# Two-layer cross-attention transformer with adapter feed-forward and quantized gated feed-forward

A Trainium2 kernel in Tile, and a series of changes to it. Each change is traced through the code, then its result is given.

The kernel runs two layers over eight 128-token blocks held in two halves of four: dense cross-attention with an adapter feed-forward, then grouped-query attention with a quantized gated feed-forward. Most large products go to TensorE as split F32R operands, a high part and a residual, accumulated in PSUM; ScalarE and VectorE evacuate, and with GpSimd they normalize and split. Keys, values and zero-corrected integer weights are staged in DRAM tiles, and the second attention is a software pipeline of six stages per unit. The last feed-forward walks fourteen chunks in `ORDER`, runs the down projection `LAG` = 3 steps behind, and sums into `acc`; chunks 0 to 2 have their first half computed early, in `early`. The framework derives semaphore waits from tile accesses and slot releases, and VectorE keeps its written order in the closing manual block.

## The inputs

The reference program's inputs, by name, type and shape:

~~~text
x: float32 [8, 128, 512]
ctx_4096: float32 [8, 128, 512]
mask_1x1xSxS2_ff0: float32 [1, 1, 128, 128]
L0_xattn_Wq: float32 [512, 512]
L0_xattn_bq: float32 [512]
L0_xattn_Wk: float32 [512, 512]
L0_xattn_bk: float32 [512]
L0_ffn_W: float32 [512, 512]
L0_ffn_b: float32 [512]
L0_ffn_A: float32 [64, 512]
L0_ffn_B: float32 [512, 64]
L0_ffn_gate_w: float32 [4, 512]
L0_ffn_gate_b: float32 [4]
L1_xattn_q_proj_w: float32 [4096, 512]
L1_xattn_k_proj_w: float32 [1024, 512]
L1_xattn_v_proj_w: float32 [1024, 512]
L1_xattn_o_proj_w: float32 [512, 4096]
L1_xattn_q_norm_w: float32 [128]
L1_xattn_k_norm_w: float32 [128]
L1_ffn_gate_w: int32 [512, 1792]
L1_ffn_gate_z: int32 [4, 1792]
L1_ffn_gate_s: float32 [4, 1792]
L1_ffn_up_w: int32 [512, 1792]
L1_ffn_up_z: int32 [4, 1792]
L1_ffn_up_s: float32 [4, 1792]
L1_ffn_down_w: int32 [1792, 512]
L1_ffn_down_z: int32 [14, 512]
L1_ffn_down_s: float32 [14, 512]
~~~

## The kernel

This version passes the check below.

~~~python
import math
from contextlib import ExitStack, nullcontext
import concourse.bass as bass
import concourse.tile as tile
from concourse import mybir
from concourse.masks import make_identity
from concourse._compat import with_exitstack
F32 = mybir.dt.float32
F32R = mybir.dt.float32r
I32 = mybir.dt.int32
AF = mybir.ActivationFunctionType
ALU = mybir.AluOpType
AX = mybir.AxisListType
PSUM = bass.MemoryType.PSUM
P = 128
D = 512
KT = D // P
NB = 8
HB = 4
TOK = HB * P
NG = 8
NREP = 4
HD = 128
IC = 1792
NI = IC // P
LN_EPS = 1e-5
RMS_EPS = 1e-5
def f32(ap):
    return ap.bitcast(F32)
@with_exitstack
def tile_layers(ctx: ExitStack, tc: tile.TileContext, t, out: bass.AP):
    nc = tc.nc
    def pool(stack, name, bufs, space=None):
        kw = {"space": space} if space is not None else {}
        return stack.enter_context(tc.tile_pool(name=name, bufs=bufs, reuse_waits="tile", **kw))
    const = pool(ctx, "const", 1)
    stage = pool(ctx, "stage", 3)
    small = pool(ctx, "small", 3)
    big = pool(ctx, "big", 2)
    dram = ctx.enter_context(tc.tile_pool(name="dram", bufs=1, space=bass.MemoryType.DRAM))
    ident = const.tile([P, P], F32, name="ident")
    make_identity(nc, ident)
    nhalf = const.tile([P, 16], F32, name="nhalf")
    nc.vector.memset(nhalf, -0.5)
    def split_pool(h, lo, src):
        nc.gpsimd.tensor_scalar(h, src, 1.0, 1.0, ALU.mult, ALU.mult)
        nc.gpsimd.tensor_tensor(lo, src, f32(h), ALU.subtract)
    def split_fast(h, lo, src):
        nc.scalar.copy(h, src)
        nc.vector.tensor_tensor(lo, src, f32(h), ALU.subtract)
    def load_split(dram_ap, h, lo, split, n=D):
        s = stage.tile([P, D], F32, name="wstage")
        nc.sync.dma_start(s[:, :n], dram_ap)
        split(h, lo, s[:, :n])
    def mm3(o, ah, al, bh, bl, start, stop):
        nc.tensor.matmul(o, ah, bl, start=start, stop=False)
        nc.tensor.matmul(o, ah, bh, start=False, stop=False)
        nc.tensor.matmul(o, al, bh, start=False, stop=stop)
    def layernorm_x(x):
        st = small.tile([P, 6], F32, name="bnst")
        nc.vector.bn_stats(st, x)
        mv = small.tile([P, 2], F32, name="mv")
        nc.vector.bn_aggr(mv, st)
        rstd = small.tile([P, 1], F32, name="rstd")
        nc.gpsimd.tensor_scalar(rstd, mv[:, 1:2], 1.0, LN_EPS, ALU.mult, ALU.add)
        nc.gpsimd.tensor_tensor(rstd, rstd, nhalf[:, 0:1], ALU.pow)
        xn = stage.tile([P, D], F32, name="xn", bufs=2)
        nc.vector.tensor_scalar(xn, x, mv[:, 0:1], rstd, ALU.subtract, ALU.mult)
        return xn
    def layernorm_t(xn, nh, nl, cols, ps_tr, extra=None, tag="tr"):
        tp = ps_tr.tile([P, KT, P], F32, name=tag)
        for k in range(KT):
            nc.tensor.transpose(tp[:, k, :], xn[:, k * P : (k + 1) * P], ident)
        nc.scalar.copy(nh[:, :, cols], tp)
        nc.vector.tensor_tensor(nl[:, :, cols], tp, f32(nh[:, :, cols]), ALU.subtract)
        if extra is not None:
            nc.scalar.copy(extra[:, :, cols], tp)
    def layernorm_T(hf, ps_tr, extra=None):
        nh = big.tile([P, KT, TOK], F32R, name="xnT_h")
        nl = big.tile([P, KT, TOK], F32R, name="xnT_l")
        for b in range(HB):
            layernorm_t(layernorm_x(xs[hf][:, b, :]), nh, nl, slice(b * P, (b + 1) * P), ps_tr, extra)
        return nh, nl
    xs = [const.tile([P, HB, D], F32, name=f"xs{hf}") for hf in range(2)]
    s0 = ctx.enter_context(ExitStack())
    cpool = pool(s0, "cpool", 1)
    kvp = pool(s0, "kvp", 2)
    w0 = pool(s0, "w0", 1)
    l0 = pool(s0, "l0", 1)
    cTh = [cpool.tile([P, KT, TOK], F32R, name=f"cT_h{hf}") for hf in range(2)]
    cTl = [cpool.tile([P, KT, TOK], F32R, name=f"cT_l{hf}") for hf in range(2)]
    def load_ctxT(hf, split):
        for k in range(KT):
            load_split(
                t["ctxT"][k * P : (k + 1) * P, hf * TOK : (hf + 1) * TOK],
                cTh[hf][:, k, :], cTl[hf][:, k, :], split,
            )
    ps_mm = pool(s0, "ps_mm", 2, PSUM)
    ps_tr = pool(s0, "ps_tr", 2, PSUM)
    ps_s = pool(s0, "ps_s", 1, PSUM)
    ps_kv = pool(s0, "ps_kv", 3, PSUM)
    wts = {}
    def tile_w0(nm):
        wts[nm] = tuple(
            w0.tile([P, KT, D], F32R, name=("wq0_" if nm == "WqT" else "wkf0_") + p) for p in "hl"
        )
    tile_w0("WqT")
    tile_w0("WkT")
    def load_w0(nm, split):
        h, lo = wts[nm]
        for k in range(KT):
            load_split(t[nm][k * P : (k + 1) * P, :], h[:, k, :], lo[:, k, :], split)
    bq_sb = w0.tile([P, KT], F32, name="bq_sb")
    bk_sb = w0.tile([P, KT], F32, name="bk_sb")
    b0 = w0.tile([P, D], F32, name="b0")
    gb = w0.tile([P, 4], F32, name="gb")
    ag = w0.tile([P, KT, P], F32, name="ag")
    bTh, bTl = (w0.tile([P, D], F32R, name=f"bT_{p}") for p in "hl")
    nc.vector.memset(ag[:, :, 68:128], 0.0)
    scale0 = 1.0 / math.sqrt(D)
    def proj_T(w, src, bias, dst):
        for j in range(KT):
            ps = ps_mm.tile([P, TOK], F32, name="mm")
            cols = slice(j * P, (j + 1) * P)
            for k in range(KT):
                mm3(
                    ps, w[0][:, k, cols], w[1][:, k, cols], src[0][:, k, :], src[1][:, k, :],
                    k == 0, k == KT - 1,
                )
            nc.scalar.activation(dst[:, j, :], ps, AF.Identity, bias=bias[:, j : j + 1])
    def layer0(hf):
        xt = xs[hf]
        xn = layernorm_T(hf, ps_tr)
        kT = l0.tile([P, KT, TOK], F32, name="k0T", bufs=2)
        proj_T(wts["WkT"], (cTh[hf], cTl[hf]), bk_sb, kT)
        yield
        qT = l0.tile([P, KT, TOK], F32, name="qx", bufs=2)
        proj_T(wts["WqT"], xn, bq_sb, qT)
        yield
        sp = ps_s.tile([P, HB, P], F32, name="s")
        for b in range(HB):
            cols = slice(b * P, (b + 1) * P)
            for j in range(KT):
                nc.tensor.matmul(
                    sp[:, b, :], qT[:, j, cols], kT[:, j, cols], start=(j == 0), stop=(j == KT - 1)
                )
        nm = small.tile([P, HB], F32, name="nm")
        nc.vector.tensor_reduce(nm, sp, AX.X, ALU.max, negate=True)
        nms = l0.tile([P, HB], F32, name="nms")
        nc.vector.tensor_scalar(nms, nm, scale0, None, ALU.mult)
        pr = l0.tile([P, HB, P], F32, name="p0")
        sm = small.tile([P, HB], F32, name="sm")
        for b in range(HB):
            nc.scalar.activation(
                pr[:, b, :], sp[:, b, :], AF.Exp, bias=nms[:, b : b + 1], scale=scale0,
                accum_out=sm[:, b : b + 1],
            )
        rs = small.tile([P, HB], F32, name="rs")
        nc.vector.reciprocal(rs, sm)
        yield
        tp = ps_tr.tile([P, HB, P], F32, name="tr")
        for b in range(HB):
            nc.tensor.transpose(tp[:, b, :], pr[:, b, :], ident)
        pTh = l0.tile([P, HB, P], F32R, name="p0T")
        pTl = l0.tile([P, HB, P], F32, name="p0").bitcast(F32R)
        nc.scalar.copy(pTh, tp)
        nc.vector.tensor_tensor(pTl, tp, f32(pTh), ALU.subtract)
        for b in range(HB):
            ch, cl = (l0.tile([P, D], F32R, name=f"cn_{p}", bufs=1) for p in "hl")
            load_split(t["ctx"][hf * HB + b], ch, cl, split_pool)
            ps = ps_mm.tile([P, D], F32, name="mm")
            mm3(ps, pTh[:, b, :], pTl[:, b, :], ch, cl, True, True)
            nc.vector.scalar_tensor_tensor(
                xt[:, b, :], ps, rs[:, b : b + 1], xt[:, b, :], ALU.mult, ALU.add
            )
        yield
        xf = l0.tile([P, KT, TOK], F32, name="qx", bufs=2)
        nh, nl = layernorm_T(hf, ps_tr, xf)
        for b in range(HB):
            nc.gpsimd.tensor_tensor(xt[:, b, :], xt[:, b, :], b0, ALU.add)
        yield
        agp = ps_s.tile([P, HB, P], F32, name="s")
        for b in range(HB):
            cols = slice(b * P, (b + 1) * P)
            for k in range(KT):
                nc.tensor.matmul(
                    agp[:, b, :], xf[:, k, cols], ag[:, k, :], start=(k == 0), stop=(k == KT - 1)
                )
        gs = l0.tile([P, HB, 4], F32, name="gs")
        nc.vector.tensor_tensor(
            gs, agp[:, :, 64:68], gb.unsqueeze(1).to_broadcast([P, HB, 4]), ALU.add
        )
        gm = l0.tile([P, HB], F32, name="gm")
        nc.vector.tensor_reduce(gm, gs, AX.X, ALU.max)
        ge = l0.tile([P, HB, 4], F32, name="ge")
        nc.vector.tensor_tensor(ge, gs, gm.unsqueeze(2).to_broadcast([P, HB, 4]), ALU.subtract)
        nc.scalar.activation(ge, ge, AF.Exp)
        gsum = l0.tile([P, HB], F32, name="gsum")
        nc.vector.tensor_reduce(gsum, ge, AX.X, ALU.add)
        nc.vector.reciprocal(gsum, gsum)
        nc.vector.tensor_tensor(ge, ge, gsum.unsqueeze(2).to_broadcast([P, HB, 4]), ALU.mult)
        top = l0.tile([P, HB], F32, name="top")
        nc.vector.tensor_reduce(top, ge, AX.X, ALU.max)
        rtop = l0.tile([P, HB], F32, name="rtop")
        nc.vector.reciprocal(rtop, top)
        fac = l0.tile([P, HB, 4], F32, name="fac")
        nc.vector.tensor_tensor(fac[:, :, 0], top, rtop, ALU.mult)
        hi = l0.tile([P, HB, 4], F32, name="ghi")
        lo_ = l0.tile([P, HB, 4], F32, name="glo")
        nc.vector.tensor_copy(hi[:, :, 3], gs[:, :, 3])
        nc.vector.tensor_tensor(hi[:, :, 2], gs[:, :, 2], gs[:, :, 3], ALU.max)
        nc.vector.tensor_tensor(hi[:, :, 1], gs[:, :, 1], hi[:, :, 2], ALU.max)
        nc.vector.tensor_copy(lo_[:, :, 1], gs[:, :, 0])
        nc.vector.tensor_tensor(lo_[:, :, 2], gs[:, :, 1], lo_[:, :, 1], ALU.max)
        nc.vector.tensor_tensor(lo_[:, :, 3], gs[:, :, 2], lo_[:, :, 2], ALU.max)
        nc.vector.tensor_tensor(fac[:, :, 1:4], hi[:, :, 1:4], lo_[:, :, 1:4], ALU.is_gt)
        nc.vector.tensor_tensor(
            fac[:, :, 1:4], fac[:, :, 1:4], fac[:, :, 0:1].to_broadcast([P, HB, 3]), ALU.mult
        )
        hm = l0.tile([P, HB, P], F32, name="p0")
        for j, (a, z) in enumerate(((0, 8), (8, 16), (16, 32), (32, 64))):
            nc.vector.tensor_tensor(
                hm[:, :, 64 + a : 64 + z], agp[:, :, a:z], fac[:, :, j : j + 1].to_broadcast([P, HB, z - a]),
                ALU.mult,
            )
        nc.scalar.copy(hm[:, :, 0:64].bitcast(F32R), hm[:, :, 64:128])
        nc.vector.tensor_tensor(
            hm[:, :, 64:128].bitcast(F32R), hm[:, :, 64:128], hm[:, :, 0:64], ALU.subtract
        )
        yield
        tp = ps_tr.tile([P, HB, P], F32, name="tr")
        for b in range(HB):
            nc.tensor.transpose(tp[:, b, :], hm[:, b, :], ident)
        hmT = l0.tile([P, HB, P], F32R, name="p0T")
        nc.scalar.copy(hmT, tp)
        wh, wl = wts["WT"]
        for b in range(HB):
            cols = slice(b * P, (b + 1) * P)
            ps = ps_mm.tile([P, D], F32, name="mm")
            for k in range(KT):
                mm3(ps, nh[:, k, cols], nl[:, k, cols], wh[:, k, :], wl[:, k, :], k == 0, False)
            nc.tensor.matmul(ps, hmT[:, b, :], bTl, start=False, stop=False)
            nc.tensor.matmul(ps, hmT[:, b, :], bTh, start=False, stop=True)
            nc.vector.tensor_tensor(xt[:, b, :], ps, xt[:, b, :], ALU.add)
    wk_st, cT_st = (l0.tile([P, KT, TOK], F32, name="qx", bufs=2) for _ in range(2))
    wq_st = l0.tile([P, KT, TOK], F32, name="k0T", bufs=2)
    for k in range(KT):
        rows = slice(k * P, (k + 1) * P)
        nc.sync.dma_start(cT_st[:, k, :], t["ctxT"][rows, 0:TOK])
        nc.sync.dma_start(wk_st[:, k, :], t["WkT"][rows, :])
    for b in range(HB):
        nc.sync.dma_start(xs[0][:, b, :], t["x"][b])
    nc.sync.dma_start(bk_sb, t["bk"])
    nc.sync.dma_start(bq_sb, t["bq"])
    for k in range(KT):
        nc.sync.dma_start(wq_st[:, k, :], t["WqT"][k * P : (k + 1) * P, :])
    h, lo = wts["WkT"]
    for k in range(KT):
        split_fast(cTh[0][:, k, :], cTl[0][:, k, :], cT_st[:, k, :])
        split_fast(h[:, k, :], lo[:, k, :], wk_st[:, k, :])
    h, lo = wts["WqT"]
    for k in range(KT):
        (split_pool if k > 1 else split_fast)(h[:, k, :], lo[:, k, :], wq_st[:, k, :])
    A, B = layer0(0), layer0(1)
    next(A)
    load_ctxT(1, split_pool)
    for b in range(HB):
        nc.sync.dma_start(xs[1][:, b, :], t["x"][HB + b])
    nc.sync.dma_start(b0, t["ffn_b"].to_broadcast([P, D]))
    nc.sync.dma_start(gb, t["gate_b"].to_broadcast([P, 4]))
    nc.sync.dma_start(ag[:, :, 0:64], t["AT"].rearrange("(k p) r -> p k r", p=P))
    nc.sync.dma_start(ag[:, :, 64:68], t["gwT"].rearrange("(k p) r -> p k r", p=P))
    bs = stage.tile([P, D], F32, name="wstage")
    nc.sync.dma_start(bs[0:64, :], t["BT"])
    nc.sync.dma_start(bs[64:128, :], t["BT"])
    split_pool(bTh, bTl, bs)
    next(B)
    next(A)
    tile_w0("WT")
    load_w0("WT", split_pool)
    next(B)
    done = False
    order = [A, B]
    while order:
        for it in list(order):
            try:
                next(it)
            except StopIteration:
                order.remove(it)
    def rms_factor(ssq, n, kind):
        ms = small.tile([P, 4], F32, name="ms" + kind)
        nc.gpsimd.tensor_scalar(ms[:, :n], ssq, 1.0 / HD, RMS_EPS, ALU.mult, ALU.add)
        r = small.tile([P, 4], F32, name="rr" + kind)
        nc.gpsimd.tensor_tensor(r[:, :n], ms[:, :n], nhalf[:, :n], ALU.pow)
        return r
    wqn = const.tile([P, HD], F32, name="wqn")
    wkn = const.tile([P, HD], F32, name="wkn")
    nc.sync.dma_start(wqn, t["qnw"].to_broadcast([P, HD]))
    nc.sync.dma_start(wkn, t["knw"].to_broadcast([P, HD]))
    nc.vector.scalar_tensor_tensor(wkn, wkn, 1.0 / math.sqrt(HD), wqn, ALU.mult, ALU.mult)
    kT_d, v_d = {}, {}
    for g in range(NG):
        for hf in range(2):
            kT_d[g, hf] = dram.tile([HD, TOK], F32, name=f"kT_d{g}_{hf}")
            v_d[g, hf] = dram.tile([2, P, HB * HD], F32, name=f"v_d{g}_{hf}")
    def kv_group(g):
        wst = kvp.tile([P, KT, 2 * HD], F32, name="wkv", bufs=1)
        nc.sync.dma_start(wst, t["kvT"][g].rearrange("(k p) n -> p k n", p=P))
        wh, wl = (kvp.tile([P, KT, 2 * HD], F32R, name=f"wkv_{p}") for p in "hl")
        for k in range(KT):
            split_fast(wh[:, k, :], wl[:, k, :], wst[:, k, :])
        for hf in range(2):
            kn = kvp.tile([P, HB, HD], F32, name="kn", bufs=1)
            vh = kvp.tile([P, HB, HD], F32R, name="vh")
            vl = kvp.tile([P, HB, HD], F32R, name="vl")
            for b0_ in (0, 2):
                ps = ps_kv.tile([P, 2, 2 * HD], F32, name="kv")
                for i in range(2):
                    cols = slice((b0_ + i) * P, (b0_ + i + 1) * P)
                    for k in range(KT):
                        mm3(
                            ps[:, i, :], cTh[hf][:, k, cols], cTl[hf][:, k, cols], wh[:, k, :], wl[:, k, :],
                            k == 0, k == KT - 1,
                        )
                ssq = small.tile([P, 2], F32, name="kssq")
                for i in range(2):
                    junk = small.tile([P, HD], F32, name="junk", bufs=2)
                    nc.scalar.activation(junk, ps[:, i, 0:HD], AF.Square, accum_out=ssq[:, i : i + 1])
                bs = slice(b0_, b0_ + 2)
                nc.scalar.copy(vh[:, bs, :], ps[:, :, HD:])
                nc.vector.tensor_tensor(vl[:, bs, :], ps[:, :, HD:], f32(vh[:, bs, :]), ALU.subtract)
                rk = rms_factor(ssq, 2, "k")
                for i in range(2):
                    nc.vector.scalar_tensor_tensor(
                        kn[:, b0_ + i, :], ps[:, i, 0:HD], rk[:, i : i + 1], wkn, ALU.mult, ALU.mult
                    )
            nc.sync.dma_start(v_d[g, hf][0], f32(vh).rearrange("p b d -> p (b d)"))
            nc.sync.dma_start(v_d[g, hf][1], f32(vl).rearrange("p b d -> p (b d)"))
            tp = ps_kv.tile([P, HB, P], F32, name="kv")
            for b in range(HB):
                nc.tensor.transpose(tp[:, b, :], kn[:, b, :], ident)
            kT = kvp.tile([P, HB, P], F32, name="kT", bufs=1)
            nc.scalar.copy(kT, tp)
            nc.sync.dma_start(kT_d[g, hf], kT.rearrange("p b d -> p (b d)"))
    for g in range(NG):
        kv_group(g)
    s0.close()
    mask_sb = const.tile([P, P], F32, name="mask_sb")
    sg_sb = const.tile([P, NI, KT], F32, name="sg_sb")
    su_sb = const.tile([P, NI, KT], F32, name="su_sb")
    sd_sb = const.tile([P, KT, NI], F32, name="sd_sb")
    nc.sync.dma_start(mask_sb, t["mask"])
    nc.sync.dma_start(sg_sb, t["gsT"].rearrange("(c p) g -> p c g", p=P))
    nc.sync.dma_start(su_sb, t["usT"].rearrange("(c p) g -> p c g", p=P))
    nc.sync.dma_start(sd_sb, t["dsT"].rearrange("(c p) g -> p c g", p=P))
    NE = 3
    LAG = 3
    fth = pool(ctx, "fth", NE)
    l1s = ctx.enter_context(ExitStack())
    pwo = pool(l1s, "pwo", 6)
    pv = pool(l1s, "pv", 3)
    pat = pool(l1s, "pat", 2)
    pk = pool(l1s, "pk", 3)
    wk = pool(l1s, "wk", 2)
    pst = pool(l1s, "pst", 5)
    pwq = pool(l1s, "pwq", 7)
    pp = l1s.enter_context(ExitStack())
    ps_q = pool(pp, "ps_q", 2, PSUM)
    ps_tr = pool(pp, "ps_tr1", 2, PSUM)
    ps_s = pool(pp, "ps_s1", 2, PSUM)
    ps_o = pool(pp, "ps_o", 2, PSUM)
    blocks = [(g, hf) for g in range(NG - 2) for hf in range(2)]
    blocks += [(NG - 2, 0), (NG - 1, 0), (NG - 1, 1), (NG - 2, 1)]
    wsets, wset = [], []
    for j, (g, hf) in enumerate(blocks):
        if j == 0 or blocks[j - 1][0] != g:
            wsets.append((g, HB * j))
        wset.append(len(wsets) - 1)
    NU = NG * NB
    INT0 = 14
    FILL = {61:3,62:4,63:7,64:4,65:12}
    wq, wo, kTt, vht, vlt = ({} for _ in range(5))
    qs, rqs, qTs, prs, pTs, aTs = ({} for _ in range(6))
    staged = {}
    def load_dma(kind, v, k):
        g = wsets[v][0]
        w = staged[kind, v, k] = pst.tile([P, D], F32, name="wst")
        if kind == "q":
            src = t["qpT"][k * P : (k + 1) * P, g * D : (g + 1) * D]
        else:
            src = t["opT"][(g * NREP + k) * HD : (g * NREP + k + 1) * HD, :]
        nc.sync.dma_start(w, src)
    def load_cut(kind, v, k):
        h, lo = ((pwq if kind == "q" else pwo).tile([P, D], F32R, name=f"w{kind}_{p}") for p in "hl")
        (split_pool if v else split_fast)(h, lo, staged.pop((kind, v, k)))
        (wq if kind == "q" else wo)[v, k] = (h, lo)
    def kv_load(g, hf):
        queue = nc.scalar if (g, hf) == blocks[0] else nc.sync
        kTt[g, hf] = pk.tile([P, HB, P], F32, name="kT")
        queue.dma_start(kTt[g, hf].rearrange("p b d -> p (b d)"), kT_d[g, hf])
        for i, (d, p) in enumerate(((vht, "h"), (vlt, "l"))):
            d[g, hf] = pv.tile([P, HB, HD], F32R, name=f"v{p}")
            queue.dma_start(f32(d[g, hf]).rearrange("p b d -> p (b d)"), v_d[g, hf][i])
    def q_stage(u):
        j, i = divmod(u, HB)
        v, cols = wset[j], slice(i * P, (i + 1) * P)
        nh, nl = xn1[blocks[j][1]]
        ps = ps_q.tile([P, D], F32, name="mm")
        for k in range(KT):
            mm3(ps, nh[:, k, cols], nl[:, k, cols], *wq[v, k], k == 0, k == KT - 1)
        q = wk.tile([P, D], F32, name="q")
        nc.scalar.copy(q, ps)
        ssq = small.tile([P, NREP], F32, name="qssq")
        for r in range(NREP):
            junk = wk.tile([P, HD], F32, name="junkq", bufs=2)
            nc.scalar.activation(
                junk, ps[:, r * HD : (r + 1) * HD], AF.Square, accum_out=ssq[:, r : r + 1]
            )
        qs[u] = q
        rqs[u] = rms_factor(ssq, NREP, "q")
    def qT_stage(u):
        tp = ps_tr.tile([P, NREP, P], F32, name="tr")
        for r in range(NREP):
            nc.tensor.transpose(tp[:, r, :], qs[u][:, r * HD : (r + 1) * HD], ident)
        qTs[u] = wk.tile([P, NREP, P], F32, name="qT", bufs=9)
        nc.scalar.copy(qTs[u], tp)
    last_s = [None]
    def s_stage(u):
        j, i = divmod(u, HB)
        sp = ps_s.tile([P, NREP, P], F32, name="s")
        for r in range(NREP):
            last_s[0] = nc.tensor.matmul(
                sp[:, r, :], qTs[u][:, r, :], kTt[blocks[j]][:, i, :], start=True, stop=True
            )
        for r in range(NREP):
            nc.vector.scalar_tensor_tensor(
                sp[:, r, :], sp[:, r, :], rqs[u][:, r : r + 1], mask_sb, ALU.mult, ALU.add
            )
        nm = small.tile([P, NREP], F32, name="nm")
        nc.vector.tensor_reduce(nm, sp, AX.X, ALU.max, negate=True)
        pr = pat.tile([P, NREP, P], F32, name="pr", bufs=3)
        sm = small.tile([P, NREP], F32, name="sm")
        for r in range(NREP):
            nc.scalar.activation(
                pr[:, r, :], sp[:, r, :], AF.Exp, bias=nm[:, r : r + 1], accum_out=sm[:, r : r + 1]
            )
        rs = small.tile([P, NREP], F32, name="rs")
        nc.vector.reciprocal(rs, sm)
        nc.gpsimd.tensor_tensor(pr, pr, rs.unsqueeze(2).to_broadcast([P, NREP, P]), ALU.mult)
        prs[u] = pr
    def pT_stage(u):
        tp = ps_tr.tile([P, NREP, P], F32, name="tr")
        for r in range(NREP):
            nc.tensor.transpose(tp[:, r, :], prs[u][:, r, :], ident)
        ph, pl = (pat.tile([P, NREP, P], F32R, name=f"pT_{p}") for p in "hl")
        nc.scalar.copy(ph, tp)
        nc.vector.tensor_tensor(pl, tp, f32(ph), ALU.subtract)
        pTs[u] = (ph, pl)
    def av_stage(u):
        j, i = divmod(u, HB)
        av = ps_o.tile([P, NREP, P], F32, name="o")
        mm3(av, vht[blocks[j]][:, i, :], vlt[blocks[j]][:, i, :], *pTs[u], True, True)
        ah, al = (pat.tile([P, NREP, P], F32R, name=f"aT_{p}") for p in "hl")
        nc.scalar.copy(ah, av)
        nc.vector.tensor_tensor(al, av, f32(ah), ALU.subtract)
        aTs[u] = (ah, al)
    def o_stage(u):
        j, i = divmod(u, HB)
        hf = blocks[j][1]
        ah, al = aTs[u]
        po = ps_o.tile([P, D], F32, name="o")
        for r in range(NREP):
            mm3(po, ah[:, r, :], al[:, r, :], *wo[wset[j], r], r == 0, r == NREP - 1)
        nc.vector.tensor_tensor(xs[hf][:, i, :], po, xs[hf][:, i, :], ALU.add)
    wint = {
        (m, c): dram.tile([P, D], F32, name=f"wint_{m}{c}") for m in ("gate", "up", "down") for c in range(NI)
    }
    def int_dma(m, c):
        wi, zi = (
            wk.tile([P, NREP, P], F32, name="qT", bufs=9).bitcast(I32).rearrange("p r c -> p (r c)")
            for _ in range(2)
        )
        staged[m, c] = (wi, zi)
        if m == "down":
            nc.sync.dma_start(wi, t["down_w"][c * P : (c + 1) * P, :])
            nc.sync.dma_start(zi, t["down_z"][c : c + 1, :].to_broadcast([P, D]))
        else:
            cols = slice(c * P, (c + 1) * P)
            nc.sync.dma_start(
                wi.rearrange("p (g c) -> p g c", c=P), t[m + "_w"][:, cols].rearrange("(g p) c -> p g c", p=P)
            )
            nc.sync.dma_start(
                zi.rearrange("p (g c) -> p g c", c=P), t[m + "_z"][:, cols].unsqueeze(0).to_broadcast([P, KT, P])
            )
    def int_sub(m, c):
        wi, zi = staged.pop((m, c))
        nc.vector.tensor_tensor(wi.bitcast(F32R), wi, zi, ALU.subtract)
        nc.sync.dma_start(wint[m, c], wi.bitcast(F32))
    early, et = {}, {}
    def spare(p):
        return pwq.tile([P, D], F32R, name=f"wq_{p}")
    def early_w(m, c):
        et[m, c] = spare("h" if m == "gate" else "l")
        nc.sync.dma_start(f32(et[m, c]), wint[m, c])
    def early_unit(m, g, c):
        if n >= NU - 1 and g % 2:
            ps = ps_s.tile([P, NREP, P], F32, name="s").rearrange("p r c -> p (r c)")
        else:
            ps = ps_q.tile([P, D], F32, name="mm")
        nh, nl = xn2[0]
        w = et[m, c][:, g * P : (g + 1) * P]
        nc.tensor.matmul(ps, w, nl[:, g, :], start=True, stop=False)
        nc.tensor.matmul(ps, w, nh[:, g, :], start=False, stop=True)
        s = (sg_sb if m == "gate" else su_sb)[:, c, g : g + 1]
        if g % 2 == 0:
            et[m, c, g] = wk.tile([P, NREP, P], F32, name="qT", bufs=9).rearrange("p r c -> p (r c)")
            nc.scalar.activation(et[m, c, g], ps, AF.Copy, scale=s)
        else:
            d = et[m, c, g - 1]
            nc.vector.scalar_tensor_tensor(d, ps, s, d, ALU.mult, ALU.add)
        if g == 3:
            nc.gpsimd.tensor_tensor(et[m, c, 0], et[m, c, 0], et[m, c, 2], ALU.add)
            if m == "gate":
                th = early[c] = fth.tile([P, TOK], F32, name="the")
                nc.scalar.activation(th, et[m, c, 0], AF.Tanh, scale=0.5)
                nc.vector.scalar_tensor_tensor(th, th, 1.0, et[m, c, 0], ALU.add, ALU.mult)
            else:
                th = early[c]
                nc.vector.scalar_tensor_tensor(th, th, 0.5, et[m, c, 0], ALU.mult, ALU.mult)
    tasks = {}
    def at(n, fn, *a):
        tasks.setdefault(n, []).append((fn, a))
    for v, (g, u0) in enumerate(wsets):
        for k in range(KT):
            at(u0 - 10 + k, load_dma, "q", v, k)
            at(u0 - 8 + k, load_cut, "q", v, k)
            at(u0 - 6 + k, load_dma, "o", v, k)
            at(u0 - 4 + k, load_cut, "o", v, k)
    for j, (g, hf) in enumerate(blocks):
        at(HB * j - 5, kv_load, g, hf)
    for i in range(3 * NI):
        m, c = ("gate", "up", "down")[i % 3], i // 3
        at(INT0 + i, int_dma, m, c)
        at(INT0 + 2 + i, int_sub, m, c)
    EW0 = min(FILL) - 2
    for c in range(NE):
        for m in ("gate", "up"):
            at(EW0 + c, early_w, m, c)
    fill = [(m, g, c) for c in range(NE) for m in ("gate", "up") for g in range(KT)]
    def filler(n, k):
        m = FILL.get(n, 0)
        for _ in range(m * (k + 1) // 6 - m * k // 6):
            if fill:
                early_unit(*fill.pop(0))
    xn2, xnb = {}, {}
    norms = {}
    for b in range(NB):
        norms[NU - (3 if b < HB else 1) * HB + b % HB] = b
    xn1 = [layernorm_T(hf, ps_tr) for hf in range(2)]
    for n in range(-10, NU + 3):
        for k, (fn, off) in enumerate((
            (s_stage, 1), (pT_stage, 0), (q_stage, 3), (av_stage, 0), (qT_stage, 2), (o_stage, -1)
        )):
            if 0 <= n + off < NU:
                hold = fn is q_stage and -1 <= n < 1
                with tc.issue_after(last_s[0].ins) if hold else nullcontext():
                    fn(n + off)
            filler(n, k)
        for fn, a in tasks.get(n, []):
            fn(*a)
        for b in [b for u, b in norms.items() if u == n - (4 if b < HB else 2)]:
            hf, i = divmod(b, HB)
            if i == 0:
                xn2[hf] = tuple(big.tile([P, KT, TOK], F32R, name=f"xnT_{p}") for p in "hl")
            layernorm_t(xnb[b], *xn2[hf], slice(i * P, (i + 1) * P), ps_q, tag="mm")
        b = norms.get(n - 1)
        if b is not None:
            xnb[b] = layernorm_x(xs[b // HB][:, b % HB, :])
    l1s.close()
    fh = pool(ctx, "fh", LAG)
    fa = pool(ctx, "fa", 1)
    fp = pool(ctx, "fp", 2)
    fw = pool(ctx, "fw", 3)
    ps_f = pool(ctx, "ps_f", 4, PSUM)
    class Tr:
        @staticmethod
        def tile(shape, dtype, name):
            return ps_f.tile([P, 2, TOK], F32, name="f")[:, 0, :].rearrange("p (k c) -> p k c", c=P)
    acc = fa.tile([P, KT, 2, TOK], F32, name="acc")
    def weights(m, c):
        wf = fw.tile([P, D], F32R, name=f"wf_{m}")
        nc.sync.dma_start(f32(wf), wint[m, c])
        return wf
    def unit(eng, wf, g, rhs, s, dst, first, hs=(0, 1)):
        ps = ps_f.tile([P, 2, TOK], F32, name="f")
        w = wf[:, g * P : (g + 1) * P]
        for hf in hs:
            rh, rl = rhs(hf)
            nc.tensor.matmul(ps[:, hf, :], w, rl, start=True, stop=False)
            nc.tensor.matmul(ps[:, hf, :], w, rh, start=False, stop=True)
        ps, dst = ps[:, hs[0] :, :], dst[:, hs[0] :, :]
        if first:
            nc.scalar.activation(dst, ps, AF.Copy, scale=s)
        elif eng == "A":
            a2 = fa.tile([P, 2, TOK], F32, name="tmp", bufs=2)
            nc.scalar.activation(a2, ps, AF.Copy, scale=s)
            nc.gpsimd.tensor_tensor(dst, dst, a2, ALU.add)
        else:
            nc.vector.scalar_tensor_tensor(dst, ps, s, dst, ALU.mult, ALU.add)
    def late(c):
        return nc.vector if c == ORDER[-1] else nc.gpsimd
    hts, wfs, gu, ths = {}, {}, {}, {}
    def up_unit(m, g, c):
        s_sb = sg_sb if m == "gate" else su_sb
        if g == 0:
            wfs[m] = weights(m, c)
        if g % 2 == 0:
            gu[m, g] = fp.tile([P, 2, TOK], F32, name=f"{m}{g}", bufs=2)
        unit(
            "V", wfs[m], g, lambda hf: (xn2[hf][0][:, g, :], xn2[hf][1][:, g, :]),
            s_sb[:, c, g : g + 1], gu[m, g - g % 2], g % 2 == 0, (1,) if c < NE else (0, 1),
        )
    def part(ap, c):
        return ap[:, 1:, :] if c < NE else ap
    def merge(m, c):
        a, b = (part(gu[m, g], c) for g in (0, 2))
        late(c).tensor_tensor(a, a, b, ALU.add)
    def silu(c):
        ga = part(gu["gate", 0], c)
        ths[c] = fh.tile([P, 2, TOK], F32, name="th", bufs=3)
        th = part(ths[c], c)
        nc.scalar.activation(th, ga, AF.Silu)
    def gated(c):
        th = ths.pop(c)
        tp = part(th, c)
        nc.vector.tensor_tensor(tp, tp, part(gu["up", 0], c), ALU.mult)
        hh, hl = (fh.tile([P, 2, TOK], F32R, name=f"h_{p}") for p in "hl")
        if c < NE:
            nc.scalar.copy(hh[:, 0, :], early[c])
        nc.scalar.copy(part(hh, c), tp)
        hts[c] = (th, hh, hl)
    def rest(c):
        th, hh, hl = hts[c]
        if c < NE:
            late(c).tensor_tensor(hl[:, 0, :], early[c], f32(hh[:, 0, :]), ALU.subtract)
        late(c).tensor_tensor(part(hl, c), part(th, c), part(f32(hh), c), ALU.subtract)
    def on_act(c):
        i = ORDER.index(c)
        return (0,) if i == NI - 1 else (1, 3) if i >= NI - LAG or i % 2 else (3,)
    def down_unit(o, c):
        if o == 0:
            wfs["down"] = weights("down", c)
        _, hh, hl = hts[c]
        unit(
            "A" if o in on_act(c) else "V", wfs["down"], o, lambda hf: (hh[:, hf, :], hl[:, hf, :]),
            sd_sb[:, o, c : c + 1], acc[:, o], c == ORDER[0],
        )
    ORDER = [3,0,4,1,5]+list(range(6,14))+[2]
    for i in range(NI - NE):
        O_ = [NE + i] + list(range(NE))[i * NE // (NI - NE) : (i + 1) * NE // (NI - NE)]
    def emit(seq, i):
        c = ORDER[i] if i < NI else NI
        cd = ORDER[i - LAG] if i >= LAG else -1
        for it in seq.split():
            k, j = it[0], it[1:]
            if k in "gu" and c < NI:
                m = "gate" if k == "g" else "up"
                merge(m, c) if j == "m" else up_unit(m, int(j), c)
            elif k == "d" and cd >= 0:
                down_unit(int(j), cd)
            elif k in "SHL" and c < NI:
                {"S": silu, "H": gated, "L": rest}[k](c)
    for c in range(NI - 1):
        emit("g0 d0 g2 g1 u0 g3 gm d1 u2 u1 d3 d2 u3 um S H L", c)
    with tc.manual_schedule(engines={mybir.EngineType.DVE}):
        emit("g0 d0 g2 g1 u0 g3 gm u2 u1 S u3 um H d1 L d3 d2", NI - 1)
        for c in range(NI, NI + LAG):
            emit("d0 d1 d2 d3", c)
    for hf in range(2):
        xt = xs[hf]
        for b in range(HB):
            tp = Tr.tile(None, None, None)
            for o in range(KT):
                nc.tensor.transpose(tp[:, o, :], acc[:, o, hf, b * P : (b + 1) * P], ident)
            nc.vector.tensor_tensor(xt[:, b, :], tp.rearrange("p o c -> p (o c)"), xt[:, b, :], ALU.add)
            nc.sync.dma_start(out[hf * HB + b], xt[:, b, :])
def kernel(**inputs):
    import numpy as np
    import concourse.bacc as bacc
    from concourse.bass_utils import run_bass_kernel_spmd
    g = {k: np.asarray(v) for k, v in inputs.items()}
    kp = g["L1_xattn_k_proj_w"].T.reshape(D, NG, HD)
    vp = g["L1_xattn_v_proj_w"].T.reshape(D, NG, HD)
    lay = {
        "x": g["x"],
        "ctx": g["ctx_4096"],
        "ctxT": g["ctx_4096"].reshape(NB * P, D).T,
        "mask": g["mask_1x1xSxS2_ff0"].reshape(P, P),
        "WqT": g["L0_xattn_Wq"].T,
        "WkT": g["L0_xattn_Wk"].T,
        "bq": g["L0_xattn_bq"].reshape(KT, P).T,
        "bk": g["L0_xattn_bk"].reshape(KT, P).T,
        "WT": g["L0_ffn_W"].T,
        "ffn_b": g["L0_ffn_b"].reshape(1, D),
        "AT": g["L0_ffn_A"].T,
        "BT": g["L0_ffn_B"].T,
        "gwT": g["L0_ffn_gate_w"].T,
        "gate_b": g["L0_ffn_gate_b"].reshape(1, 4),
        "qpT": g["L1_xattn_q_proj_w"].T,
        "kvT": np.concatenate([kp, vp], axis=2).transpose(1, 0, 2),
        "opT": g["L1_xattn_o_proj_w"].T,
        "qnw": g["L1_xattn_q_norm_w"].reshape(1, HD),
        "knw": g["L1_xattn_k_norm_w"].reshape(1, HD),
        "gate_w": g["L1_ffn_gate_w"],
        "gate_z": g["L1_ffn_gate_z"],
        "gsT": g["L1_ffn_gate_s"].T,
        "up_w": g["L1_ffn_up_w"],
        "up_z": g["L1_ffn_up_z"],
        "usT": g["L1_ffn_up_s"].T,
        "down_w": g["L1_ffn_down_w"],
        "down_z": g["L1_ffn_down_z"],
        "dsT": g["L1_ffn_down_s"].T,
    }
    lay = {k: np.ascontiguousarray(v) for k, v in lay.items()}
    nc = bacc.Bacc("TRN2", target_bir_lowering=False, num_devices=1)
    aps, arrays = {}, {}
    for k, a in lay.items():
        arrays[f"in_{k}"] = a
        aps[k] = nc.dram_tensor(f"in_{k}", a.shape, mybir.dt.from_np(a.dtype), kind="ExternalInput").ap()
    o = nc.dram_tensor("out_0", (NB, P, D), F32, kind="ExternalOutput").ap()
    with tile.TileContext(nc, schedule_with_timeline_sim=True) as tc:
        tile_layers(tc, aps, o)
    r = run_bass_kernel_spmd(nc, [arrays], core_ids=[0])
    return r.results[0]["out_0"]
~~~

## The check

Each version is built for the chip and then run in the instruction-level simulator with its race detector on. The run must end, and the outputs must be finite and agree with the reference within bounds. A version can fail by a data race (a PSUM bank conflict among them), a semaphore race, a deadlock, NaN or inf, wrong values, a read of memory that it has not written, or a refusal by the build. The simulator fills memory that was never written with NaN and refuses most reads of bytes that still belong to an earlier tile. Tile gives a tile its slot at its first write; tiles of one tag take their slots in the order in which the code first writes them, while other ready work may be reordered; a deadlock over slots is found when the kernel is built.

## Change 1, to the kernel above

~~~diff
--- before.py
+++ after.py
@@ -646,15 +646,23 @@
         late(c).tensor_tensor(part(hl, c), part(th, c), part(f32(hh), c), ALU.subtract)
     def on_act(c):
         i = ORDER.index(c)
-        return (0,) if i == NI - 1 else (1, 3) if i >= NI - LAG or i % 2 else (3,)
-    def down_unit(o, c):
-        if o == 0:
+        return (1,3) if i==11 else (3,)
+    def down_unit(o, c, hs=None, eng=None):
+        if o == 0 and hs != (1,):
             wfs["down"] = weights("down", c)
-        _, hh, hl = hts[c]
+        hh, hl = first_h if hs == (0,) else hts[c][1:]
+        if eng is None:
+            eng = "A" if o in on_act(c) else "V"
         unit(
-            "A" if o in on_act(c) else "V", wfs["down"], o, lambda hf: (hh[:, hf, :], hl[:, hf, :]),
-            sd_sb[:, o, c : c + 1], acc[:, o], c == ORDER[0],
+            eng, wfs["down"], o, lambda hf: (hh[:, hf, :], hl[:, hf, :]),
+            sd_sb[:, o, c : c + 1], acc[:, o], c == ORDER[0], hs or (0, 1),
         )
+    first_h = []
+    def first_half():
+        c = ORDER[-1]
+        first_h.extend(fh.tile([P, 1, TOK], F32R, name=f"h1_{p}", bufs=1) for p in "hl")
+        nc.scalar.copy(first_h[0][:, 0, :], early[c])
+        nc.gpsimd.tensor_tensor(first_h[1][:, 0, :], early[c], f32(first_h[0][:, 0, :]), ALU.subtract)
     ORDER = [3,0,4,1,5]+list(range(6,14))+[2]
     for i in range(NI - NE):
         O_ = [NE + i] + list(range(NE))[i * NE // (NI - NE) : (i + 1) * NE // (NI - NE)]
~~~

The diff makes `on_act` send output 1 and 3 at index 11 and only output 3 elsewhere to ScalarE, gives `down_unit` optional `hs` and `eng`, and defines `first_half`. Two things are to be checked: whether `down_unit` called without `hs` still covers both halves with the right `hh` and `hl`, and whether the re-routed updates of `acc` stay ordered within the manual VectorE schedule.

`emit` calls `down_unit(int(j), cd)`, so `hs` and `eng` are `None`. Then `hs != (1,)` holds and output 0 of each chunk loads `wfs["down"]`; `hs == (0,)` is false, so `hts[c][1:]` yields `hh, hl` out of `(th, hh, hl)`; and `hs or (0, 1)` hands `unit` both halves. For chunk 2, `gated` and `rest` write half 0 from `early[c]` and half 1 through `part`, so each operand has been written.

After the ScalarE copies of chunk `ORDER[0]`, `acc[:, 0]` and `acc[:, 2]` take thirteen VectorE updates, `acc[:, 3]` thirteen GpSimd adds, and `acc[:, 1]` VectorE updates except at index 11. In the manual block the VectorE update of output 1 at index 12 reads what the GpSimd add of index 11 wrote, and the tracked dependency makes it wait. That add needs a ScalarE copy, four matmuls, one of two `tmp` slots and one of four `f` slots. All of these wait only on work written before the stalled VectorE instruction, so the order closes no circle.

Verdict: it passes the check.

Result: the version passed the check.

## Change 2, on top of change 1

~~~diff
--- before.py
+++ after.py
@@ -95,10 +95,10 @@
                 t["ctxT"][k * P : (k + 1) * P, hf * TOK : (hf + 1) * TOK],
                 cTh[hf][:, k, :], cTl[hf][:, k, :], split,
             )
-    ps_mm = pool(s0, "ps_mm", 2, PSUM)
     ps_tr = pool(s0, "ps_tr", 2, PSUM)
     ps_s = pool(s0, "ps_s", 1, PSUM)
     ps_kv = pool(s0, "ps_kv", 3, PSUM)
+    ps_mm = pool(s0, "ps_mm", 2, PSUM)
     wts = {}
     def tile_w0(nm):
         wts[nm] = tuple(
@@ -365,10 +365,10 @@
     pst = pool(l1s, "pst", 5)
     pwq = pool(l1s, "pwq", 7)
     pp = l1s.enter_context(ExitStack())
-    ps_q = pool(pp, "ps_q", 2, PSUM)
     ps_tr = pool(pp, "ps_tr1", 2, PSUM)
     ps_s = pool(pp, "ps_s1", 2, PSUM)
     ps_o = pool(pp, "ps_o", 2, PSUM)
+    ps_q = pool(pp, "ps_q", 2, PSUM)
     blocks = [(g, hf) for g in range(NG - 2) for hf in range(2)]
     blocks += [(NG - 2, 0), (NG - 1, 0), (NG - 1, 1), (NG - 2, 1)]
     wsets, wset = [], []
@@ -517,7 +517,12 @@
             nc.scalar.activation(et[m, c, g], ps, AF.Copy, scale=s)
         else:
             d = et[m, c, g - 1]
-            nc.vector.scalar_tensor_tensor(d, ps, s, d, ALU.mult, ALU.add)
+            if (m, g) in (("gate",3),("up",3)):
+                a2 = wk.tile([P, NREP, P], F32, name="qT", bufs=9).rearrange("p r c -> p (r c)")
+                nc.scalar.activation(a2, ps, AF.Copy, scale=s)
+                nc.gpsimd.tensor_tensor(d, d, a2, ALU.add)
+            else:
+                nc.vector.scalar_tensor_tensor(d, ps, s, d, ALU.mult, ALU.add)
         if g == 3:
             nc.gpsimd.tensor_tensor(et[m, c, 0], et[m, c, 0], et[m, c, 2], ALU.add)
             if m == "gate":
@@ -582,10 +587,6 @@
     fp = pool(ctx, "fp", 2)
     fw = pool(ctx, "fw", 3)
     ps_f = pool(ctx, "ps_f", 4, PSUM)
-    class Tr:
-        @staticmethod
-        def tile(shape, dtype, name):
-            return ps_f.tile([P, 2, TOK], F32, name="f")[:, 0, :].rearrange("p (k c) -> p k c", c=P)
     acc = fa.tile([P, KT, 2, TOK], F32, name="acc")
     def weights(m, c):
         wf = fw.tile([P, D], F32R, name=f"wf_{m}")
@@ -598,11 +599,12 @@
             rh, rl = rhs(hf)
             nc.tensor.matmul(ps[:, hf, :], w, rl, start=True, stop=False)
             nc.tensor.matmul(ps[:, hf, :], w, rh, start=False, stop=True)
-        ps, dst = ps[:, hs[0] :, :], dst[:, hs[0] :, :]
+        sl = slice(hs[0], hs[-1] + 1)
+        ps, dst = ps[:, sl, :], dst[:, sl, :]
         if first:
             nc.scalar.activation(dst, ps, AF.Copy, scale=s)
         elif eng == "A":
-            a2 = fa.tile([P, 2, TOK], F32, name="tmp", bufs=2)
+            a2 = fa.tile([P, 2, TOK], F32, name="tmp", bufs=2)[:, sl, :]
             nc.scalar.activation(a2, ps, AF.Copy, scale=s)
             nc.gpsimd.tensor_tensor(dst, dst, a2, ALU.add)
         else:
@@ -635,13 +637,13 @@
         tp = part(th, c)
         nc.vector.tensor_tensor(tp, tp, part(gu["up", 0], c), ALU.mult)
         hh, hl = (fh.tile([P, 2, TOK], F32R, name=f"h_{p}") for p in "hl")
-        if c < NE:
+        if c < NE and c != ORDER[-1]:
             nc.scalar.copy(hh[:, 0, :], early[c])
         nc.scalar.copy(part(hh, c), tp)
         hts[c] = (th, hh, hl)
     def rest(c):
         th, hh, hl = hts[c]
-        if c < NE:
+        if c < NE and c != ORDER[-1]:
             late(c).tensor_tensor(hl[:, 0, :], early[c], f32(hh[:, 0, :]), ALU.subtract)
         late(c).tensor_tensor(part(hl, c), part(th, c), part(f32(hh), c), ALU.subtract)
     def on_act(c):
@@ -649,12 +651,12 @@
         return (1,3) if i==11 else (3,)
     def down_unit(o, c, hs=None, eng=None):
         if o == 0 and hs != (1,):
-            wfs["down"] = weights("down", c)
+            wfs["down", c] = weights("down", c)
         hh, hl = first_h if hs == (0,) else hts[c][1:]
         if eng is None:
             eng = "A" if o in on_act(c) else "V"
         unit(
-            eng, wfs["down"], o, lambda hf: (hh[:, hf, :], hl[:, hf, :]),
+            eng, wfs["down", c], o, lambda hf: (hh[:, hf, :], hl[:, hf, :]),
             sd_sb[:, o, c : c + 1], acc[:, o], c == ORDER[0], hs or (0, 1),
         )
     first_h = []
@@ -666,32 +668,43 @@
     ORDER = [3,0,4,1,5]+list(range(6,14))+[2]
     for i in range(NI - NE):
         O_ = [NE + i] + list(range(NE))[i * NE // (NI - NE) : (i + 1) * NE // (NI - NE)]
+    DOWN = {i: (i - LAG,) for i in range(LAG, NI + LAG)}
     def emit(seq, i):
         c = ORDER[i] if i < NI else NI
-        cd = ORDER[i - LAG] if i >= LAG else -1
         for it in seq.split():
             k, j = it[0], it[1:]
             if k in "gu" and c < NI:
                 m = "gate" if k == "g" else "up"
                 merge(m, c) if j == "m" else up_unit(m, int(j), c)
-            elif k == "d" and cd >= 0:
-                down_unit(int(j), cd)
+            elif k == "a":
+                down_unit(int(j), ORDER[-1], (0,), AE[int(j)])
+            elif k == "d":
+                for p in DOWN.get(i, ()):
+                    down_unit(int(j), ORDER[p])
             elif k in "SHL" and c < NI:
                 {"S": silu, "H": gated, "L": rest}[k](c)
-    for c in range(NI - 1):
-        emit("g0 d0 g2 g1 u0 g3 gm d1 u2 u1 d3 d2 u3 um S H L", c)
+    AE, BE = "VAVA", "VAVA"
+    for i in range(NI - 1):
+        if i == NI - 3:
+            first_half()
+        emit("g0 d0 g2 g1 u0 g3 gm d1 u2 u1 d3 d2 u3 um S H L", i)
     with tc.manual_schedule(engines={mybir.EngineType.DVE}):
-        emit("g0 d0 g2 g1 u0 g3 gm u2 u1 S u3 um H d1 L d3 d2", NI - 1)
-        for c in range(NI, NI + LAG):
-            emit("d0 d1 d2 d3", c)
-    for hf in range(2):
-        xt = xs[hf]
-        for b in range(HB):
-            tp = Tr.tile(None, None, None)
-            for o in range(KT):
-                nc.tensor.transpose(tp[:, o, :], acc[:, o, hf, b * P : (b + 1) * P], ident)
-            nc.vector.tensor_tensor(xt[:, b, :], tp.rearrange("p o c -> p (o c)"), xt[:, b, :], ALU.add)
-            nc.sync.dma_start(out[hf * HB + b], xt[:, b, :])
+        emit("g0 d0 a0 g2 g1 a1 u0 g3 gm a2 u2 u1 S a3 u3 um H d1 L d3 d2", NI - 1)
+        for i in range(NI, NI + LAG - 1):
+            emit("d0 d1 d2 d3", i)
+        for o in range(KT):
+            down_unit(o, ORDER[-1], (1,), BE[o])
+        for hf in range(2):
+            xt = xs[hf]
+            for b in range(0, HB, 2):
+                tp = ps_f.tile([P, 2, TOK], F32, name="f")
+                for i in range(2):
+                    cols = slice((b + i) * P, (b + i + 1) * P)
+                    for o in range(KT):
+                        nc.tensor.transpose(tp[:, i, o * P : (o + 1) * P], acc[:, o, hf, cols], ident)
+                for i in range(2):
+                    nc.vector.tensor_tensor(xt[:, b + i, :], tp[:, i, :], xt[:, b + i, :], ALU.add)
+                    nc.sync.dma_start(out[hf * HB + b + i], xt[:, b + i, :])
 def kernel(**inputs):
     import numpy as np
     import concourse.bacc as bacc
~~~

The diff runs the last chunk's down projection by halves, keys down weights by chunk, pairs the closing transposes, moves two early accumulations per chunk off VectorE and reorders PSUM pools. Two things are to be checked: whether every half of `hh` and `hl` that `down_unit` reads has been written, and whether three `wf_down` slots suffice while the last chunk's weights are held across other chunks.

`first_half()` runs when `i == NI - 3`, step 11. ScalarE writes `first_h[0][:, 0, :]` and GpSimd `first_h[1][:, 0, :]`, both from `early[2]`. Tokens `a0` to `a3` pass `(0,)`, so `hh, hl = first_h`, only index 0 is read, and `sl` is `slice(0, 1)`. `gated` and `rest` write chunk 2's own tiles in half 1 alone, and the last loop passes `(1,)`, reading half 1 alone. Steps 14 and 15 take `ORDER[11]` and `ORDER[12]`, chunks 12 and 13, whose halves are both written.

The last five `wf_down` tiles are first written in the order chunk 10, 11, 2, 12, 13. Chunk 2 holds one slot from `a0` to the end. Chunk 12 needs the slot of chunk 10, last read in step 12; chunk 13 needs that of chunk 11, last read by `d2` of step 13. Neither wait involves chunk 2's slot. The key `wfs["down", c]` keeps chunk 11's weights for `d1 d3 d2` after `a0` loads chunk 2's, and the `(1,)` calls find chunk 2's again.

The closing transposes and adds, now in the manual block, wait only on `acc` updates and `f` tiles written before them. In written order the early units hold at most three `qT` tiles, `a2` included, next to those of the queries, and the integer weights have left that tag by step 57, so nine slots suffice. The moved PSUM pools still need eight banks in each phase.

Verdict: it passes the check.

Result: the version passed the check.

## Change 3, on top of change 1

~~~diff
--- before.py
+++ after.py
@@ -635,7 +635,7 @@
         tp = part(th, c)
         nc.vector.tensor_tensor(tp, tp, part(gu["up", 0], c), ALU.mult)
         hh, hl = (fh.tile([P, 2, TOK], F32R, name=f"h_{p}") for p in "hl")
-        if c < NE:
+        if c < NE and c != ORDER[-1]:
             nc.scalar.copy(hh[:, 0, :], early[c])
         nc.scalar.copy(part(hh, c), tp)
         hts[c] = (th, hh, hl)
~~~

The diff makes `gated` skip the copy of `early[c]` into `hh[:, 0, :]` when the chunk is `ORDER[-1]`. Two things are to be checked: whether the subtraction in `rest` reads only parts of `hh` that have been written, and whether `down_unit` takes half 0 of that chunk from a tile that holds `early[c]`.

For chunk 2, which is `ORDER[-1]`, `gated` now writes only `part(hh, c)`, that is `hh[:, 1:, :]`. `hh` tiles share `LAG` = 3 slots. When step 13 reaches `H`, chunks 12 and 13 still await their down steps, so the slot is the one chunk 11 held, and half 0 keeps chunk 11's bytes. `rest` has kept the test `c < NE`. At `L` of the same step it issues `late(c).tensor_tensor(hl[:, 0, :], early[c], f32(hh[:, 0, :]), ALU.subtract)` on VectorE. This reads `hh[:, 0, :]`, bytes of an earlier tile, and the simulator refuses it.

`down_unit(int(j), cd)` leaves `hs` as `None`, so half 0 of chunk 2 also comes from `hts[c][1:]` and not from `first_h`. The second matmul of `d0` in step 16 would read the same unwritten half; the VectorE subtraction of step 13 comes first, because the first matmul of `d0` needs its result. On a chip the same stale bytes would enter `hl` and `hh` and cancel in their sum, except for rounding.

Verdict: it reads memory that it has not written, or goes out of bounds.

Result: the version read memory that it had not written, or went out of bounds.

~~~text
RuntimeError: Attempt to read data for sbuf tensor h_h_10642 (id: 2105) accessed memory that's potentially conflicting with
  - h_h_10397 (line 637, id: 2073)
~~~

## Change 4, on top of change 2

~~~diff
--- before.py
+++ after.py
@@ -382,6 +382,7 @@
     wq, wo, kTt, vht, vlt = ({} for _ in range(5))
     qs, rqs, qTs, prs, pTs, aTs = ({} for _ in range(6))
     staged = {}
+    last_s, last_pr = [None], [None]
     def load_dma(kind, v, k):
         g = wsets[v][0]
         w = staged[kind, v, k] = pst.tile([P, D], F32, name="wst")
@@ -392,7 +393,8 @@
         nc.sync.dma_start(w, src)
     def load_cut(kind, v, k):
         h, lo = ((pwq if kind == "q" else pwo).tile([P, D], F32R, name=f"w{kind}_{p}") for p in "hl")
-        (split_pool if v else split_fast)(h, lo, staged.pop((kind, v, k)))
+        with tc.issue_after(last_pr[0].ins) if last_pr[0] else nullcontext():
+            (split_pool if v else split_fast)(h, lo, staged.pop((kind, v, k)))
         (wq if kind == "q" else wo)[v, k] = (h, lo)
     def kv_load(g, hf):
         queue = nc.scalar if (g, hf) == blocks[0] else nc.sync
@@ -424,7 +426,6 @@
             nc.tensor.transpose(tp[:, r, :], qs[u][:, r * HD : (r + 1) * HD], ident)
         qTs[u] = wk.tile([P, NREP, P], F32, name="qT", bufs=9)
         nc.scalar.copy(qTs[u], tp)
-    last_s = [None]
     def s_stage(u):
         j, i = divmod(u, HB)
         sp = ps_s.tile([P, NREP, P], F32, name="s")
@@ -446,7 +447,7 @@
             )
         rs = small.tile([P, NREP], F32, name="rs")
         nc.vector.reciprocal(rs, sm)
-        nc.gpsimd.tensor_tensor(pr, pr, rs.unsqueeze(2).to_broadcast([P, NREP, P]), ALU.mult)
+        last_pr[0] = nc.gpsimd.tensor_tensor(pr, pr, rs.unsqueeze(2).to_broadcast([P, NREP, P]), ALU.mult)
         prs[u] = pr
     def pT_stage(u):
         tp = ps_tr.tile([P, NREP, P], F32, name="tr")
@@ -567,7 +568,7 @@
             (s_stage, 1), (pT_stage, 0), (q_stage, 3), (av_stage, 0), (qT_stage, 2), (o_stage, -1)
         )):
             if 0 <= n + off < NU:
-                hold = fn is q_stage and -1 <= n < 1
+                hold = fn is q_stage and -1 <= n < 0
                 with tc.issue_after(last_s[0].ins) if hold else nullcontext():
                     fn(n + off)
             filler(n, k)
@@ -651,12 +652,12 @@
         return (1,3) if i==11 else (3,)
     def down_unit(o, c, hs=None, eng=None):
         if o == 0 and hs != (1,):
-            wfs["down", c] = weights("down", c)
+            wfs["down"] = weights("down", c)
         hh, hl = first_h if hs == (0,) else hts[c][1:]
         if eng is None:
             eng = "A" if o in on_act(c) else "V"
         unit(
-            eng, wfs["down", c], o, lambda hf: (hh[:, hf, :], hl[:, hf, :]),
+            eng, wfs["down"], o, lambda hf: (hh[:, hf, :], hl[:, hf, :]),
             sd_sb[:, o, c : c + 1], acc[:, o], c == ORDER[0], hs or (0, 1),
         )
     first_h = []
~~~

The diff queues weight splits behind the latest softmax product through `last_pr`, shortens the `q_stage` hold by one step, and stores down weights under the single key `wfs["down"]`. Two things are to be checked: whether the added GpSimd ordering edges leave the slot waits free of a cycle, and whether each `down_unit` call finds its own chunk's weights in `wfs["down"]`.

Each `load_cut` edge starts at a softmax product written before the split. That product, from `s_stage(n + 1)`, needs queries from `q_stage(n + 1)`, written two steps earlier. A `q` cut for set `v` is written at steps `u0 - 8` to `u0 - 5`, when the product belongs to a unit of an earlier set; an `o` cut feeds only `o_stage`. No product therefore needs the split queued behind it, and slot waits on `pwq` or `pwo` lead to stages of earlier sets. The edges close no circle.

Step 13 is `g0 d0 a0 g2 g1 a1 u0 g3 gm a2 u2 u1 S a3 u3 um H d1 L d3 d2`. `d0` stores chunk 11's weights in `wfs["down"]`; `a0` passes `(0,)`, so it overwrites the key with chunk 2's. `d1`, `d3` and `d2` load nothing and multiply chunk 11's `hh` and `hl` by chunk 2's weights. Step 15 then stores chunk 13's, and the closing `(1,)` calls for chunk 2 use those on half 1. `acc` collects wrong products in both places.

Verdict: it gives wrong values.

Result: the version gave wrong values.

~~~text
output 0 (8, 128, 512): relative error 1.061e-01 (under 2e-2 is asked for); farthest at (6, 82, 205): 3.184299945831299 for -0.37878966331481934
~~~

## Change 5, to the kernel above

~~~diff
--- before.py
+++ after.py
@@ -99,6 +99,7 @@
     ps_tr = pool(s0, "ps_tr", 2, PSUM)
     ps_s = pool(s0, "ps_s", 1, PSUM)
     ps_kv = pool(s0, "ps_kv", 3, PSUM)
+    ps_mm = pool(s0, "ps_mm", 2, PSUM)
     wts = {}
     def tile_w0(nm):
         wts[nm] = tuple(
@@ -635,13 +636,13 @@
         tp = part(th, c)
         nc.vector.tensor_tensor(tp, tp, part(gu["up", 0], c), ALU.mult)
         hh, hl = (fh.tile([P, 2, TOK], F32R, name=f"h_{p}") for p in "hl")
-        if c < NE:
+        if c < NE and c != ORDER[-1]:
             nc.scalar.copy(hh[:, 0, :], early[c])
         nc.scalar.copy(part(hh, c), tp)
         hts[c] = (th, hh, hl)
     def rest(c):
         th, hh, hl = hts[c]
-        if c < NE:
+        if c < NE and c != ORDER[-1]:
             late(c).tensor_tensor(hl[:, 0, :], early[c], f32(hh[:, 0, :]), ALU.subtract)
         late(c).tensor_tensor(part(hl, c), part(th, c), part(f32(hh), c), ALU.subtract)
     def on_act(c):
~~~

The diff opens a second `ps_mm` pool after `ps_kv`, and makes `gated` and `rest` skip half 0 of `hh` and `hl` for chunk `ORDER[-1]`. Two things are to be checked: whether the PSUM pools open together fit in eight banks, and whether `down_unit` reads only halves of `hh` and `hl` that have been written.

The first `ps_mm` stays open and the second rebinds the name before any function using it runs. `proj_T` and `layer0` therefore draw every `mm` tile from the second pool. Slots belong to a tag, so the first pool, with no tile, takes no bank. In use are `ps_tr` 2, `ps_s` 1, `ps_kv` 3 and `ps_mm` 2, eight banks in all.

For chunk 2, `ORDER[-1]`, `gated` and `rest` now write only half 1 of `hh` and `hl`. Each tag has `LAG` = 3 slots; with chunks 12 and 13 still waiting for their down steps, both tiles get the slots chunk 11 held, and half 0 keeps chunk 11's bytes. `down_unit` calls `unit` with the default `hs=(0, 1)`. At `d0` of step 16 the matmul with `rl` comes first and reads `hl[:, 0, :]`, bytes of an earlier tile, which is refused. The next matmul would meet the same fault in `hh[:, 0, :]`. A chip would multiply chunk 11's activations by chunk 2's weights.

Verdict: it reads memory that it has not written, or goes out of bounds.

Result: the version read memory that it had not written, or went out of bounds.

~~~text
RuntimeError: Attempt to read data for sbuf tensor h_l_10657 (id: 2111) accessed memory that's potentially conflicting with
  - h_l_10410 (line 638, id: 2078)
~~~

## Change 6, to the kernel above

~~~diff
--- before.py
+++ after.py
@@ -641,7 +641,7 @@
         hts[c] = (th, hh, hl)
     def rest(c):
         th, hh, hl = hts[c]
-        if c < NE:
+        if c < NE and c != ORDER[-1]:
             late(c).tensor_tensor(hl[:, 0, :], early[c], f32(hh[:, 0, :]), ALU.subtract)
         late(c).tensor_tensor(part(hl, c), part(th, c), part(f32(hh), c), ALU.subtract)
     def on_act(c):
~~~

The diff makes `rest` leave out the write of `hl[:, 0, :]` for chunk `ORDER[-1]`, while `gated` still copies `early[c]` into `hh[:, 0, :]`. Two things are to be checked: whether chunks 0 and 1 still get both halves of `hl`, and whether `hl[:, 0, :]` of chunk 2 holds its residual when `down_unit` passes it to the matmul.

`ORDER[-1]` is 2. Chunks 0 and 1 meet both `c < NE` and `c != ORDER[-1]`, so GpSimd writes their `hl[:, 0, :]` and the following line writes `part(hl, c)`, half 1. From chunk 3 on, `part` returns the whole tile. All of these have both halves.

For chunk 2 only `hl[:, 1:, :]` is written, by VectorE at `L` of step 13. That first write gives the tile one of the `LAG` = 3 slots of `h_l`. Chunks 12 and 13 have yet to be read by their down steps, so it is the slot of chunk 11, and half 0 still holds chunk 11's bytes. At step 16, `down_unit(0, 2)` unpacks `_, hh, hl = hts[c]` and calls `unit` with the default `hs=(0, 1)`. The first matmul, for `hf` = 0, takes `rl` = `hl[:, 0, :]`, which chunk 2 has not written in this slot. The simulator refuses such a read of an earlier tile's bytes. On a chip chunk 11's residual would be added to the sum, wrong by an amount of rounding size.

Verdict: it reads memory that it has not written, or goes out of bounds.

Result: the version read memory that it had not written, or went out of bounds.

~~~text
RuntimeError: Attempt to read data for sbuf tensor h_l_10653 (id: 2111) accessed memory that's potentially conflicting with
  - h_l_10406 (line 637, id: 2078)
~~~
